# A change to a kernel

A Trainium2 kernel in raw Bass. Each change is traced through the code before it is run; then its result is given, and at the end why.

## The inputs

From the reference program:

~~~python
kernel_name = 'mk_gnn_preln_d4_gnn_r8_a6dd3f'
~~~

The reference program's inputs, by name, type and shape:

~~~text
x: float32 [6250, 64]
src: int32 [200000]
dst: int32 [200000]
edge_attr_16: float32 [200000, 16]
edge_attr_32: float32 [200000, 32]
L0_gnn_W_msg: float32 [2, 144, 128]
L0_gnn_b_msg: float32 [2, 128]
L0_gnn_W_ih: float32 [2, 192, 128]
L0_gnn_W_hh: float32 [2, 192, 64]
L0_gnn_b_ih: float32 [2, 192]
L0_gnn_b_hh: float32 [2, 192]
L1_gnn_W1: float32 [64, 128]
L1_gnn_b1: float32 [128]
L1_gnn_W2: float32 [128, 64]
L1_gnn_b2: float32 [64]
L2_gnn_W_l: float32 [64, 64]
L2_gnn_b_l: float32 [64]
L2_gnn_W_r: float32 [64, 64]
L2_gnn_W_e: float32 [16, 64]
L2_gnn_b_e: float32 [64]
L3_gnn_W1: float32 [64, 160]
L3_gnn_b1: float32 [64]
L3_gnn_W2: float32 [64, 64]
L3_gnn_b2: float32 [64]
L3_gnn_w_ih: float32 [192, 64]
L3_gnn_w_hh: float32 [192, 64]
L3_gnn_b_ih: float32 [192]
L3_gnn_b_hh: float32 [192]
~~~

## The kernel

This version passes the check below. Parts that the changes do not touch are left out, as marked.

~~~python
import concourse.bass as bass
from concourse import mybir
from contextlib import ExitStack
P = 128
N = 6250
E = 200000
H = 64
F16, F32 = 16, 32
NT = -(-N // P)
TB = 4
NB = -(-NT // TB)
NTP = NB * TB
CH = -(-E // P)
CHE = CH + 12
CHP = 13 * P
# ... lines 16 to 29 left out
SC = 6
SMAX = -(-(CH + 1) // (2 * SC))
RAW = 2 * 2 * SC
RBG = 4
RBLK = RBG * RAW
RBMAX = -(-SMAX // RBG)
EPS = 1e-5
DW = 8
WT = P // DW
NW = NT * WT
WL = 16
WK = 7
# ... lines 42 to 48 left out
DENSE = 4
# ... lines 50 to 53 left out
HX = H + 2 + E16W
# ... lines 55 to 58 left out
f16 = mybir.dt.float16
# ... lines 60 to 65 left out
AX = mybir.AxisListType.X
ds = bass.ds
def gnn(nc, D, out):
    with ExitStack() as ctx:
        def sb(name, shape, dt=f32):
            return ctx.enter_context(nc.sbuf_tensor(name, shape, dt))
        def ps(name, shape):
            return ctx.enter_context(nc.psum_tensor(name, shape, f32))
        def sem(name):
            return ctx.enter_context(nc.semaphore(name))
# ... lines 76 to 96 left out
        x = sb("x", [P, NTP, H])
        x_flat = x[:, :, :].rearrange("p t f -> p (t f)")
# ... lines 99 to 106 stand in the diff
        dinv = sb("dinv", [P, NTP])
        rcnt = sb("rcnt", [P, NTP])
        has = sb("has", [P, NTP])
        src_i = sb("src_i", [P, CHP], i32)
        dst_s = sb("dst_s", [P, CHP], i16)
        late = sb("late", [P, 2 * CHP])
        lokey = x_flat[:, CHP:2 * CHP]
        dst_i = late[:, CHP:2 * CHP].bitcast(i32)
        key_pairs = late[:, :].bitcast(f16).rearrange("p (c j) -> p c j", j=GW)
        tile_tab = sb("tile_tab", [1, NT + 1, 7], i32)
        win_tab = x_flat[0:1, 0:2 * NW].bitcast(i32).rearrange("o (t a w) -> o t a w", a=2, w=WT)
        flag = sb("flag", [1, 4], i32)
        iota_h = sb("iota_h", [P, WC], f16)
        neg_base = sb("neg_base", [P, NTP])
        pcol_i = sb("pcol_i", [P, 1], i32)
        pcol = sb("pcol", [P, 1])
# ... lines 123 to 127 left out
        zeros = sb("zeros", [P, RBLK])
# ... lines 129 to 131 left out
        W = {k: sb("sb_" + k, list(a.shape)) for k, a in D.items() if k[0] == "w"}
        scr = sb("scr", [P, 3 * CHP])
# ... lines 134 to 148 stand in the diff
        eparts_h = stat_w[:, 0:6 * SC * E16W].bitcast(bf16).rearrange(
            "p (b k j f w) -> p b k j f w", b=2, k=3, j=SC, w=2)[:, :, :, :, :, 1]
        otile = stat_w[:, 6 * SC * E16W:6 * SC * E16W + P * SC].bitcast(bf16).rearrange("p (b d j) -> p b d j", b=2, j=SC)
        visit_tab = stat_w[0:1, 0:VW * 5].bitcast(i32).rearrange("o (b a w) -> o b a w", a=5, w=4)
        group_tab = stat_w[0:1, VW * 5:VW * 5 + GL].bitcast(i32)
        ge_visit = stat_w[:, 0:VW // 2].bitcast(bf16)
        ge_here = stat_w[:, VW // 2:VW].bitcast(bf16)
        vcol = sb("vcol", [P, 4])
        vcol_h = sb("vcol_h", [P, 2], bf16)
        itiles = sb("itiles", [P, P, SC], i16)
        rowp = scr[0:1, 0:2 * P].rearrange("o (p a) -> o p a", a=2)
        rowf = scr[0:1, 2 * P:6 * P].rearrange("o (a p) -> o a p", p=P)
        rowg = scr[0:1, 10 * P:14 * P + 8].rearrange("o (a p) -> o a p", p=P + 2)[:, :, 0:P + 1]
        rowi = scr[0:1, 6 * P:10 * P].bitcast(i32).rearrange("o (a p) -> o a p", p=P)
# ... lines 163 to 176 left out
        lo_end = NT * F16 + 2 * NW + WT * P * GW // 2
        lo_words = [cand_flat[:, 0:P], cand_flat[:, P:2 * P], dif_flat[:, 0:P], dif_flat[:, P:2 * P],
                    scr[:, lo_end:lo_end + P], scr[:, lo_end + P:lo_end + 2 * P]]
        oh_lo = [a.bitcast(bf16).rearrange("p (s j) -> p s j", j=GW) for a in lo_words]
        iota_w = scr[:, NT * F16 + 2 * NW:NT * F16 + 2 * NW + WT * P * GW // 2].bitcast(f16).rearrange(
            "p (w s j) -> p w s j", w=WT, j=GW)
        last_rows = scr[:, 0:NT * F16].rearrange("p (t f) -> p t f", f=F16)
        srch = x_flat[:, 0:CHP].bitcast(i32)
# ... lines 185 to 191 stand in the diff
        rexp = dif_flat[:, RBLK:2 * RBLK]
        rmax = sb("rmax", [P, 2])
        raw0 = x_flat[:, 0:NT * RBLK // 2].bitcast(bf16)
        base = sb("base", [P, NT])
        rall = [arena[:, 8192 + k * NT * RBLK:8192 + (k + 1) * NT * RBLK].rearrange("p (t k) -> p t k", k=RBLK)
# ... lines 197 to 201 left out
        def late_part(width):
            lp[0] += width
            assert lp[0] <= 2 * CHP
            return late[:, lp[0] - width:lp[0]]
# ... lines 206 to 209 left out
        low_b = late_part(CHP // 2).bitcast(bf16)
        low_i = late[:, CHP // 2:CHP // 2 + CHP].bitcast(i32)
        row_g = late[0:1, CHP // 2 + CHP:CHP // 2 + CHP + VW]
        edge_used = [0]
        def edge_part(width):
            edge_used[0] += width
            assert edge_used[0] <= 3 * CHP
            return scr[:, edge_used[0] - width:edge_used[0]]
# ... lines 218 to 241 left out
        hT_odd = late[0:HX, 0:TB * P]
# ... lines 243 to 255 left out
        bank_z = [ps_z[0], ps_z[1], ps_t, ps_a]
        bank_w = [ps_z[0], ps_z[1], ps_t, ps_a]
# ... lines 258 to 282 stand in the diff
        s_win = sem("s_win")
        s_winf = [sem(f"s_winf{i}") for i in range(GF)]
# ... lines 285 to 312 left out
        s_ohf = [sem(f"s_ohf{b}") for b in range(2)]
        s_rawc = sem("s_rawc")
# ... lines 315 to 321 stand in the diff
        s_lgd = sem("s_lgd")
        s_hrdy = sem("s_hrdy")
# ... lines 324 to 372 left out
        def bc(ap2, n):
            return ap2.unsqueeze(2).broadcast_to([ap2.shape[0], ap2.shape[1], n])
# ... lines 375 to 377 left out
        def visits(eng, block, first, last):
            lim = [(1, NG), (0, PAD_C), (0, NT - 1), (0, NT - 1), (0, PAD_C)]
            _, vals = nc.values_load_multi_w_load_instructions(
                visit_tab[0:1, ds(block, 1), first:last, :].rearrange("o b a w -> o (b a w)"), engines=[eng.engine],
# ... lines 382 to 385 left out
        def all_visits(eng, first, last, visit):
            for n, regs in enumerate(visits(eng, 0, first, last)):
                visit(n, n, *regs)
            with eng.Fori(1, NV // 4 - 1) as i:
                for m, regs in enumerate(visits(eng, i, first, last)):
                    visit(None, m, *regs)
            for n0 in (NV // 4 * 4 - 4, NV // 4 * 4):
                for m, regs in enumerate(visits(eng, n0 // 4, first, last)):
                    if n0 + m < NV:
                        visit(n0 + m, m, *regs)
        def load_windows(eng, t, first):
            _, vals = nc.values_load_multi_w_load_instructions(
                win_tab[0:1, ds(t, 1), first:2, :].rearrange("o t a w -> o (t a w)"), engines=[eng.engine],
                min_val=0, max_val=CH, skip_runtime_bounds_check_because="chunk numbers and counts")
            lim = [(0, CH - 1), (0, GWMAX - 1)][first:]
            vals = [nc.s_assert_within(r, *lim[k // WT], skip_runtime_bounds_check_because="the search bounds it")
                    for k, r in enumerate(vals)]
            return [(k % GF, GF + k % 2, k, *vals[k::WT]) for k in range(WT)]
        def load_range(eng, t, which=(0, 1)):
            lim = [(0, CH - 1), (1, GMAX), (0, NT * GMAX), (1, SMAX), (1, RBMAX), (1, RBG), (0, CH - 1)]
            k0, k1 = which[0], which[-1] + 1
            _, vals = nc.values_load_multi_w_load_instructions(
                tile_tab[0:1, ds(t, 1), k0:k1].rearrange("o w a -> o (w a)"), engines=[eng.engine],
                min_val=0, max_val=NT * GMAX, skip_runtime_bounds_check_because="chunk numbers and counts")
# ... lines 410 to 451 stand in the diff
                sp.dma_start(a_dram[ds(t, 1), :, :].rearrange("o p c -> p (o c)"), amat_w[b]).then_inc(s_ast[b], 16)
            def stored(b):
# ... lines 454 to 463 left out
            sp.dma_start(low_i, D["dst_lin"].rearrange("(p k) -> p k", p=P)).then_inc(s_dl, 16)
            sp.dma_start(x[:, :, :], D["x_nm"].rearrange("p (t f) -> p t f", f=H)).then_inc(s_x, 16)
# ... lines 466 to 521 left out
            sp.wait_ge(s_out, 1)
            sp.sem_inc(s_out, -1)
            sp.dma_start(out, x[:, :, :].rearrange("p t f -> p (t f)")).then_inc(s_load, 16)
# ... lines 525 to 536 stand in the diff
            pool.affine_select(out=ident[:, :], in_=ident[:, :], compare_op=ALU.not_equal, fill=1.0,
                               base=0, pattern=[[-1, P]], channel_multiplier=1)
            pool.memset(ident_h[:, :], 0.0).then_inc(s_pool, 1)
            pool.wait_ge(s_pool, 1)
            pool.sem_inc(s_pool, -1)
            pool.affine_select(out=ident_h[:, :], in_=ident_h[:, :], compare_op=ALU.not_equal, fill=1.0,
                               base=0, pattern=[[-1, P]], channel_multiplier=1)
            pool.memset(zeros[:, :], 0.0)
# ... lines 545 to 551 stand in the diff
            with pool.Fori(0, NT) as t:
                lo, _, _, ng = load_range(pool, t, (0, 1, 2, 3))
                with pool.Fori(0, ng) as g:
                    c = first_chunk(pool, lo, g, 2 * SC, CH - 1)
                    for b in range(2):
                        features = e16a[:, ds(c + b * SC, SC), :]
                        pool.wait_ge(s_e3f, 1)
                        pool.sem_inc(s_e3f, -1)
                        pool.tensor_tensor(eparts[:, b, 1, :, :], features, upper(features), ALU.subtract).then_inc(s_pool, 1)
                        pool.wait_ge(s_pool, 1)
                        pool.sem_inc(s_pool, -1)
                        pool.tensor_tensor(eparts[:, b, 2, :, :], eparts[:, b, 1, :, :], eparts_h[:, b, 1, :, :],
                                           ALU.subtract).then_inc(s_e3, 1)
            pool.wait_ge(s_last, 1)
            pool.sem_inc(s_last, -1)
            for t in range(NT):
                pool.indirect_dma_start(last_rows[:, t, :], None, D["e16"],
# ... lines 569 to 571 left out
            def spread():
                pool.wait_ge(s_twd, 1)
                pool.sem_inc(s_twd, -1)
                with pool.Fori(0, NT) as t:
                    lo, ng = load_range(pool, t)
                    with pool.Fori(0, ng) as g:
                        c = first_chunk(pool, lo, g)
                        for b in range(TH):
                            pool.wait_ge(s_gf[b], 1)
                            pool.sem_inc(s_gf[b], -1)
                            pool.tensor_copy(idx_st[:, 2 * b:2 * b + 2], src_i[:, ds(c + 2 * b, 2)]).then_inc(s_idx, 1)
# ... lines 583 to 622 left out
            for g in range(NG):
                pool.wait_ge(s_free, 1)
                pool.sem_inc(s_free, -1)
                for j in range(GC):
                    pool.indirect_dma_start(
                        grow[:, g % RING, j, :], None, ptable,
                        bass.IndirectOffsetOnAxis(ap=src_i[:, g * GC + j:g * GC + j + 1], axis=0)).then_inc(s_row[g % RING], 16)
        @block.scalar
        def _(act):
# ... lines 632 to 685 left out
            act.wait_ge(s_tab, 1)
            act.sem_inc(s_tab, -1)
            act.wait_ge(s_e16, 16)
            with act.Fori(0, NT) as t:
                lo, _, _, ng, nr, n0 = load_range(act, t, (0, 1, 2, 3, 4, 5))
                def columns(g, to, at):
                    c = first_chunk(act, lo, g, 2 * SC, CH - 1)
                    for b in range(2):
                        act.wait_ge(s_e1f, 1)
                        act.sem_inc(s_e1f, -1)
                        act.copy(eparts[:, b, 0, :, :], e16a[:, ds(c + b * SC, SC), :]).then_inc(s_e1, 1)
# ... lines 697 to 710 left out
            for k in range(3):
# ... lines 712 to 714 left out
                act.copy(W[f"w_h{k}"][:, :], bank_c[k][0:HX, 0:256]).then_inc(s_wcd, 1)
# ... lines 716 to 789 left out
            def edge_rows(c, m):
                act.dma_start(dst_rows[:, m, :], low_dram[ds(c * P, GC * P)].partition_broadcast(P)).then_inc(s_db[m], 16)
# ... lines 792 to 804 left out
        def _(pe):
# ... lines 806 to 829 left out
            def edge_net():
                def new(t, m):
# ... lines 832 to 839 left out
                    for j in range(GC):
                        for p in range(3):
                            last = pe.matmul(z[:, j * H:(j + 1) * H], onehotT[:, m, j * P:(j + 1) * P],
                                             qsp[:, ds(t, 1), p * H:(p + 1) * H], start=False, stop=j == GC - 1 and p == 2)
                    last.then_inc(s_z, 1)
                def seg(m):
                    pe.wait_ge(s_rl, 1)
                    pe.sem_inc(s_rl, -1)
                    for j in range(GC):
                        last = pe.matmul(ps_d[:, m % 2, 0:3 * H], masks[:, m, :, j], msg_h[:, m, j, :, :],
                                         start=j == 0, stop=j == GC - 1)
                    last.then_inc(s_sg, 1)
# ... lines 852 to 859 left out
            def front(u, hh):
                pe.wait_ge(s_stg, 1)
                pe.sem_inc(s_stg, -1)
                if u:
                    for j in range(TB):
                        last = pe.transpose(ps_t[:, j * P:(j + 1) * P], stage[:, j, :], ident[:, :])
                if hh:
                    for j in range(TB):
                        last = pe.transpose(ps_m[0:HX, j * P:(j + 1) * P], hstage[:, j, :], ident[:, :])
                last.then_inc(s_tp, 1)
# ... lines 870 to 874 left out
            def gate_products(k, odd=False):
                g, u, hh = (ps_g_odd, uT_odd, hT_odd) if odd else (ps_g, uT, hT)
                for j in range(TB):
                    col = slice(j * P, (j + 1) * P)
                    pe.matmul(g[:, j, :], hh[:, col], W[f"w_h{k}"][:, :], start=True, stop=False)
                    last = pe.matmul(g[:, j, 0:3 * H], u[:, col], W[f"w_i{k}"][:, :], start=False, stop=True)
                last.then_inc(s_gt, 1)
# ... lines 882 to 898 left out
            def tile(k, b):
# ... lines 900 to 903 left out
                for i in range(NT):
                    last = pe.matmul(ps_z[b % 2][:, 0:3 * H], amat[b][:, i, :], hsp[k % 2][:, i, :],
                                     start=(i == 0), stop=(i == NT - 1))
                last.then_inc(s_d, 1)
# ... lines 908 to 912 left out
            def late_rows():
                pe.wait_ge(s_hst, 1)
                pe.sem_inc(s_hst, -1)
                for j in range(TB):
                    last = pe.transpose(ps_m[0:HX, j * P:(j + 1) * P], hstage[:, j, :], ident[:, :])
                last.then_inc(s_tp, 1)
            def late_products():
# ... lines 920 to 923 left out
                for j in range(TB):
                    last = pe.matmul(ps_pq[:, j, :], hT[0:H + 2, j * P:(j + 1) * P], W["w_pq"][:, :], start=True, stop=True)
                last.then_inc(s_pq, 1)
            def layer(k, first=None, second=None, hh=None, pq=False):
# ... lines 928 to 933 left out
                def gates():
# ... lines 935 to 941 left out
                    if hh is None:
                        for j in range(TB):
                            last = second(j, slice(j * P, (j + 1) * P))
                        last.then_inc(s_gt, 1)
# ... lines 946 to 987 left out
            def build_tile(t, dense=False):
                if True:
                    for i, rest, _, more in load_windows(pe, t, 1):
                        pe.wait_ge(s_winf[i], 1)
                        pe.sem_inc(s_winf[i], -1)
                        def group(u):
                            pe.wait_ge(s_wsem, 1)
                            pe.sem_inc(s_wsem, -1)
                            for j in range(GW):
                                m = pe.matmul(bank_w[i][:, 0:WC], oh_lo[u][:, :, j], oh_hi[:, u, j, :],
# ... lines 998 to 1000 left out
                        with pe.If(more):
                            with pe.Fori(0, more):
                                for u in (GF, GF + 1) if dense else (rest,):
# ... lines 1004 to 1009 stand in the diff
            pe.sem_inc(s_tab, -1)
            pe.wait_ge(s_vt, 1)
# ... lines 1012 to 1016 left out
            def stats_tile(t, i):
# ... lines 1018 to 1022 left out
                with pe.Fori(0, ng):
                    for b in range(2):
# ... lines 1025 to 1028 left out
                        for j in range(SC):
# ... lines 1030 to 1035 left out
                        for j in range(SC):
                            m = pe.matmul(sums, otile[:, b, :, j], eparts_h[:, b, :, j, :], start=False, stop=False)
                        m.then_inc(s_ohf[b], 1)
                pe.matmul(sums, zrow_h[0:1, 0:P], zrow_h[0:1, 0:3 * E16W], start=False, stop=True).then_inc(s_st, 1)
            with pe.Fori(0, NT // 2) as i:
# ... lines 1041 to 1046 stand in the diff
                pe.matmul(bank_c[k][:, 256:256 + 3 * H], W[f"w_a{k}"][:, :], W[f"w_i{k}"][:, :], start=True,
                          stop=True).then_inc(s_wc, 1)
            pe.wait_ge(s_wcd, 3)
# ... lines 1050 to 1052 left out
            with pe.Fori(0, DENSE) as t:
                build_tile(t, True)
            with pe.Fori(DENSE, NT) as t:
# ... lines 1056 to 1058 left out
            for b in range(NB):
# ... lines 1060 to 1062 left out
                for j in range(TB):
                    last = pe.transpose((ps_m, ps_acc)[b % 2][0:H, j * P:(j + 1) * P], aux[:, b * TB + j, :], ident[:, :])
                last.then_inc(s_tp, 1)
# ... lines 1066 to 1070 left out
            pe.matmul(ps_d[0:1, 0, 0:VW], vcol_h[:, 0:1], ge_visit, start=True, stop=True)
            pe.matmul(ps_d[0:1, 1, 0:VW], vcol_h[:, 1:2], ge_visit, start=True, stop=True)
            pe.matmul(ps_m[0:1, 0:GL], vcol_h[:, 1:2], ge_here[:, 0:GL], start=True, stop=True).then_inc(s_rows, 1)
# ... lines 1074 to 1078 left out
            pe.matmul(ps_m[0:1, 0:1], ones_c[:, :], lohi[:, 7:8], start=True, stop=True).then_inc(s_flag1, 1)
# ... lines 1080 to 1103 left out
        def _(v):
            def link(ins):
                ins.then_inc(s_v, 1)
                v.wait_ge(s_v, 1)
                v.sem_inc(s_v, -1)
            def block_of(buf, b):
                return buf[:, ds(b * TB, TB), :]
            def norm():
                link(v.reduce_sum(mu[:, :], x[:, :, :], AX))
                link(v.tensor_scalar(mu[:, :], mu[:, :], 1.0 / H, None, ALU.mult))
                v.tensor_tensor(pair[:, :, H:], x[:, :, :], bc(mu[:, :], H), ALU.subtract).then_inc(s_sq, 1)
# ... lines 1115 to 1161 left out
            def edge_net():
# ... lines 1163 to 1167 left out
                def turned(m):
                    v.wait_ge(s_db[m], 16)
                    v.sem_inc(s_db[m], -16)
                    v.tensor_scalar(onehotT[:, m, :], dst_rows[:, m, :], pcol[:, 0:1], None, ALU.is_equal).then_inc(s_ohT, 1)
# ... lines 1172 to 1179 left out
                def visit(n, m, g1, c2, t2, before):
# ... lines 1181 to 1198 left out
                    v.tensor_tensor(msg[:, m, :, 1, :], msg[:, m, :, 0, :], msg_h[:, m, :, 0, :], ALU.subtract).then_inc(s_v, 1)
# ... lines 1200 to 1206 left out
                    v.tensor_tensor(msg[:, m, :, 2, :], msg[:, m, :, 1, :], msg_h[:, m, :, 1, :], ALU.subtract).then_inc(s_rl, 1)
# ... lines 1208 to 1350 left out
            def split(parts, rows, rest, scale=1.0):
                v.sem_inc(s_sp1, 1)
                for t0, t1 in SPLIT:
                    v.wait_ge(s_sp2, 1)
                    v.sem_inc(s_sp2, -1)
                    v.scalar_tensor_tensor(out=rest[:, t0:t1, :], in0=rows[:, t0:t1, :], scalar=scale,
                                           in1=parts[:, t0:t1, 0:H], op0=ALU.mult, op1=ALU.subtract).then_inc(s_sp1, 1)
                for t0, t1 in SPLIT:
                    v.wait_ge(s_sp2, 1)
                    v.sem_inc(s_sp2, -1)
                    v.tensor_tensor(rest[:, t0:t1, :], rest[:, t0:t1, :], parts[:, t0:t1, H:2 * H],
                                    ALU.subtract).then_inc(s_sp1, 1)
# ... lines 1363 to 1389 left out
            def first_sums():
# ... lines 1391 to 1393 left out
                def tile(t, b):
# ... lines 1395 to 1399 left out
                    link(v.tensor_reduce(pair[:, ds(t, 1), 0:H],
                                         ps_z[b % 2][:, 0:3 * H].rearrange("p (k f) -> p f k", k=3), AX, ALU.add))
# ... lines 1402 to 1406 left out
            def build_tile(t, b, dense=False):
                v.wait_ge(s_keys, 1)
                v.sem_inc(s_keys, -1)
                for i, rest, k, lo, more in load_windows(v, t, 0):
                    def group(c, u):
                        v.wait_ge(s_woh[u], 1)
                        v.sem_inc(s_woh[u], -1)
                        v.tensor_tensor(oh_lo[u], iota_w[:, k, :, :],
                                        key_pairs[:, ds(c + b * CHP, 1), :].broadcast_to([P, P, GW]), ALU.is_equal)
# ... lines 1416 to 1420 left out
                    with v.If(more):
                        with v.Fori(0, more) as g:
                            if dense:
                                for a in range(2):
                                    group(first_chunk(v, lo + (GW + a * GW), g, 2 * GW, CHB - GW), GF + a)
# ... lines 1426 to 1433 stand in the diff
            v.tensor_scalar(cidx0[:, :], cidx[:, 0:RBMAX], float(P * 2 * SC * RBG), float(-P * 2 * SC * RBG),
# ... lines 1435 to 1445 stand in the diff
            link(v.tensor_scalar(lohi[:, 5:6], pcol[:, :], float(P // 2 - 1), None, ALU.add))
            link(v.tensor_copy(pw_i[:, 3:4], lohi[:, 5:6]))
            link(v.tensor_scalar(pw_i[:, 1:2], pw_i[:, 3:4], 23, None, ALU.logical_shift_left))
# ... lines 1449 to 1481 stand in the diff
            link(v.tensor_scalar(rowf[:, 3, :], rowf[:, 3, :], float(-(-(1 << 16) // (2 * SC))), None, ALU.mult))
            link(v.tensor_copy(rowi[:, 2, :], rowf[:, 3, :]))
            link(v.tensor_scalar(rowi[:, 0, :], rowi[:, 2, :], 16, None, ALU.arith_shift_right))
            link(v.tensor_copy(rowf[:, 0, :], rowi[:, 0, :]))
            link(v.tensor_scalar(rowf[:, 2, :], rowf[:, 2, :], float(GC - 1), None, ALU.add))
# ... lines 1487 to 1490 left out
            link(v.tensor_scalar(rowf[:, 3, :], rowf[:, 0, :], float(RBG - 1), None, ALU.add))
            link(v.tensor_copy(rowi[:, 2, :], rowf[:, 3, :]))
            link(v.tensor_scalar(rowi[:, 3, :], rowi[:, 2, :], 2, None, ALU.arith_shift_right))
# ... lines 1494 to 1510 stand in the diff
                link(v.tensor_scalar(rowi[:, 3, :], rowi[:, 2, :], 14, None, ALU.arith_shift_right))
                link(v.tensor_copy(to, rowi[:, 3, :]))
            here, last, ahead = rowg[:, 1, 0:P], rowg[:, 3, 1:], rowg[:, 3, 0:P]
            sixths(here, rowp[:, :, 0])
            link(v.tensor_scalar(rowf[:, 3, :], rowp[:, :, 1], 1.0, -1.0, ALU.max, ALU.add))
            v.memset(rowg[:, 3, 0:1], -1.0)
            v.memset(rowf[:, 1, :], 1.0)
            sixths(last, rowf[:, 3, :])
            link(v.tensor_tensor(last, last, here, ALU.max))
            v.tensor_tensor(rowg[:, 2, 0:P], ahead, here, ALU.subtract)
            link(v.tensor_tensor(rowf[:, 2, :], last, here, ALU.subtract))
            link(v.tensor_tensor_scan(rowf[:, 3, :], rowf[:, 2, :], rowf[:, 1, :], 0.0, ALU.add, ALU.add))
            link(v.scalar_tensor_tensor(out=rowg[:, 0, 0:P], in0=rowf[:, 3, :], scalar=-1.0, in1=rowf[:, 2, :],
                                        op0=ALU.add, op1=ALU.subtract))
            link(v.tensor_scalar(rowg[:, 2, 0:NT], rowg[:, 2, 0:NT], 1.0, None, ALU.add))
# ... lines 1526 to 1532 stand in the diff
                v.sem_inc(s_st, -1)
                v.tensor_reduce(aux[:, ds(t, 1), 0:E16W], ps_d[:, i, 0:3 * E16W].rearrange("p (k f) -> p f k", k=3),
                                AX, ALU.add).then_inc(s_stf[i], 1)
                v.tensor_copy(base[:, ds(t, 1)], cidx[:, ds(lo, 1)])
                with v.If(v.snap(nr - 1)):
# ... lines 1538 to 1540 left out
                    with v.Fori(1, nr) as r:
                        link(v.tensor_scalar(rkey_i, raw[:, ds(r * RBLK, RBLK)].bitcast(i32), 23, None,
                                             ALU.logical_shift_right))
                        link(v.tensor_copy(rexp, rkey_i))
                        link(v.scalar_tensor_tensor(out=rsel, in0=rexp, scalar=cidx0[:, ds(r, 1)], in1=rkey,
                                                    op0=ALU.add, op1=ALU.add))
                        link(v.scalar_tensor_tensor(out=rsel, in0=rexp, scalar=1.0,
                                                    in1=rsel, op0=ALU.is_ge, op1=ALU.mult))
                        link(v.reduce_max(rmax[:, 1:2], rsel, AX))
                        link(v.tensor_tensor(rmax[:, 0:1], rmax[:, 0:1], rmax[:, 1:2], ALU.max))
                    link(v.tensor_scalar(last_f[:, ds(t, 1)], rmax[:, 0:1], cidx[:, ds(lo, 1)], None, ALU.add))
            def stats_tile(t, before_it):
                lo, _, _, ng, nr = load_range(v, t, (0, 1, 2, 3, 4))
                link(v.tensor_scalar(itiles[:, :, :], itiles[:, :, :], float(P), None, ALU.add))
                def group(g):
                    c = first_chunk(v, lo, g, 2 * SC, CH - 1)
                    for b in range(2):
# ... lines 1558 to 1561 left out
                        v.tensor_tensor(otile[:, b, :, :], dst_s[:, ds(c + b * SC, SC)].unsqueeze(1).broadcast_to([P, P, SC]),
                                        itiles[:, :, :], ALU.is_equal).then_inc(s_oh, 1)
                group(0)
                before_it()
                with v.If(v.snap(nr - 1)):
                    with v.Fori(1, nr) as r:
                        link(v.tensor_copy(raw[:, ds(r * RBLK, RBLK)], zeros[:, :]))
# ... lines 1569 to 1576 left out
            with v.Fori(0, NT // 2) as i:
                stats_tile(i * 2 + 1, lambda: stats_end(i * 2, 0))
                stats_tile(i * 2 + 2, lambda: stats_end(i * 2 + 1, 1))
# ... lines 1580 to 1586 stand in the diff
            v.tensor_scalar(ge_visit, iota_h[:, 0:VW], vcol[:, 0:1], None, ALU.is_ge)
            v.tensor_scalar(ge_here, iota_h[:, 0:VW], vcol[:, 1:2], None, ALU.is_ge).then_inc(s_ge, 1)
            link(v.tensor_copy(rall[0], raw0.rearrange("p (t k) -> p t k", k=RBLK)))
            link(v.tensor_scalar(rall[1].bitcast(i32), rall[0].bitcast(i32), 23, None, ALU.logical_shift_right))
            link(v.tensor_copy(rall[0], rall[1].bitcast(i32)))
            link(v.tensor_tensor(rall[1], rall[0], rkey.unsqueeze(1).broadcast_to([P, NT, RBLK]), ALU.add))
            link(v.scalar_tensor_tensor(out=rall[1], in0=rall[0], scalar=1.0, in1=rall[1], op0=ALU.is_ge, op1=ALU.mult))
            link(v.reduce_max(rstd[:, 0:NT], rall[1], AX))
# ... lines 1595 to 1601 stand in the diff
            v.wait_ge(s_sqd, 1)
            v.sem_inc(s_sqd, -1)
# ... lines 1604 to 1608 left out
            link(v.tensor_scalar(last_f[:, :], last_f[:, :], 0.0, float(E - 1), ALU.max, ALU.min))
            link(v.tensor_copy(last_i[:, :], last_f[:, :]))
            v.sem_inc(s_last, 1)
            v.tensor_scalar(dsub, dst_i, 3, 26, ALU.bitwise_and, ALU.logical_shift_left)
            link(v.tensor_scalar(dsel, dst_i[:, 0:CHB], 2, 1, ALU.logical_shift_right, ALU.bitwise_and))
            link(v.tensor_scalar(dsub, dsub, ONES_F, None, ALU.bitwise_or))
            link(v.tensor_tensor(dst_word[:, :, 1], dsub_f[:, 0:CHB], dsel, ALU.mult))
            v.tensor_scalar(srch, src_i[:, :], P - 1, None, ALU.bitwise_and)
            link(v.tensor_tensor(dst_word[:, :, 0], dsub_f[:, 0:CHB], dst_word[:, :, 1], ALU.subtract))
            link(v.tensor_scalar(dsub, dst_i, 3, None, ALU.logical_shift_right))
            link(v.tensor_scalar(lokey, dsub, float(P), None, ALU.mult))
            link(v.tensor_tensor(lokey, lokey, srch, ALU.add))
            link(v.tensor_scalar(srch, src_i[:, :], 7, None, ALU.logical_shift_right))
            for w in range(WT):
                v.tensor_scalar(iota_w[:, w, :, :], bc(iota_h[:, 0:P], GW), float(w * P), None, ALU.add)
# ... lines 1624 to 1635 stand in the diff
            with v.Fori(0, DENSE // 2) as i:
                build_tile(i * 2, 0, True)
                build_tile(i * 2 + 1, 1, True)
            with v.Fori(DENSE // 2, NT // 2) as i:
# ... lines 1640 to 1644 left out
            link(v.tensor_tensor(aux[:, 0:NT, 32:32 + F16], last_rows, bc(has[:, 0:NT], F16), ALU.mult))
            link(v.tensor_copy(aux[:, :, 48:49], has[:, :].unsqueeze(2)))
            v.memset(aux[:, :, 49:50], 1.0).then_inc(s_stg, 1)
# ... lines 1648 to 1654 left out
            link(v.reduce_max(lohi[:, 6:7], ored, AX))
            v.tensor_scalar(lohi[:, 7:8], lohi[:, 6:7], 1.0, None, ALU.min).then_inc(s_or, 1)
# ... lines 1657 to 1719 left out
def kernel(**inputs):
# ... lines 1721 to 1723 left out
    I = {k: np.asarray(a) for k, a in inputs.items()}
    def edges(a, pad):
# ... lines 1726 to 1770 left out
    D = {k: nc.dram_tensor("in_" + k, a.shape, mybir.dt.from_np(a.dtype), kind="ExternalInput").ap()
# ... lines 1772 to 1777 left out
~~~

## The check

Each version is built for the chip and then run in the instruction-level simulator with its race detector on. The run must end, and the outputs must be finite and agree with the reference within bounds. A version can fail by a data race, a semaphore race, a deadlock, NaN or inf, wrong values, a read of memory that it has not written, or a refusal by the build. The simulator fills memory that was never written with NaN and refuses most reads of bytes that still belong to an earlier tile.

## Change 1, to the kernel above

~~~diff
--- before.py
+++ after.py
@@ -99,8 +99,6 @@
         h = sb("h", [P, NTP, H])
         aux = h
         h_flat = h[:, :, :].rearrange("p t f -> p (t f)")
-        cmin = h_flat[:, 0:CHP]
-        cmax = h_flat[:, CHP:2 * CHP]
         deg = sb("deg", [P, NTP])
         mu = sb("mu", [P, NTP])
         rstd = sb("rstd", [P, NTP])
@@ -134,15 +132,11 @@
         hsp = [a.bitcast(bf16).rearrange("p (t f) -> p t f", f=3 * H) for a in (scr[:, 0:NT * 3 * H // 2], hsp_odd)]
         raw = scr[:, 0:2 * CHP]
         cidx_i = scr[:, 0:CHP].bitcast(i32)
-        cpick = scr[:, CHP:2 * CHP]
-        cidx_f = scr[:, 0:CHP]
         cidx = scr[:, 2 * CHP:3 * CHP]
         mm13 = sb("mm13", [P, 2, 13])
         mu4 = sb("mu4", [P, TB])
         rstd4 = sb("rstd4", [P, TB])
         lohi = sb("lohi", [P, 8])
-        wlohi = sb("wlohi", [P, WK, 2])
-        wedge = sb("wedge", [P, 2, WK])
         onehot = sb("onehot", [P, GC, P], bf16)
         stat_w = sb("stat_w", [P, VW * 5 + GL])
         eparts = stat_w[:, 0:6 * SC * E16W].rearrange("p (b k j f) -> p b k j f", b=2, k=3, j=SC)
@@ -185,7 +179,11 @@
         dsub = lokey.bitcast(i32)
         dsub_f = lokey
         dsel = dst_word[:, :, 0].bitcast(i32)
-        roww = scr[0:1, NT * F16:NT * F16 + 2 * NW]
+        bound_words = [a[:, k * (NW // 2):(k + 1) * (NW // 2)] for a, n in ((scr, 8), (stat_w, 4), (late, 4)) for k in range(n)]
+        bounds = [a.bitcast(bf16) for a in bound_words]
+        edges = x_flat[:, NT * RBLK // 2:NT * RBLK // 2 + NW // 2].bitcast(f16)
+        first_row = late[0:1, 0:NW]
+        end_row = late[0:1, NW:2 * NW]
         rkey_i = cand_flat[:, 0:RBLK].bitcast(i32)
         rkey = cand_flat[:, RBLK:2 * RBLK]
         rsel = dif_flat[:, 0:RBLK]
@@ -258,25 +256,19 @@
         bank_c = [ps_t, ps_a, ps_m]
         table = nc.dram_tensor("table", (NT * P, 3 * H), bf16).ap()
         ptable = nc.dram_tensor("ptable", (NT * P, H), f32).ap()
-        wlohi_dram = nc.dram_tensor("wlohi_dram", (P * WK, 2), f32).ap()
         a_dram = nc.dram_tensor("a_dram", (NT, P, TC // 4), f32).ap()
-        mm_dram = nc.dram_tensor("mm_dram", (2, CHP), f32).ap()
         low_dram = nc.dram_tensor("low_dram", (CHP * P,), bf16).ap()
-        lohi_dram = nc.dram_tensor("lohi_dram", (P, 2), f32).ap()
         s_x = sem("s_x")
         s_load = sem("s_load")
         s_cst = sem("s_cst")
         s_cst2 = sem("s_cst2")
         s_mm = sem("s_mm")
-        s_mmd = sem("s_mmd")
-        s_mmb = sem("s_mmb")
-        s_lh = sem("s_lh")
-        s_lhd = sem("s_lhd")
-        s_lhr = sem("s_lhr")
+        s_dst = sem("s_dst")
+        s_edge = sem("s_edge")
+        s_zero = sem("s_zero")
+        s_bnd = sem("s_bnd")
+        s_bndf = sem("s_bndf")
         s_tab = sem("s_tab")
-        s_wl = sem("s_wl")
-        s_wld = sem("s_wld")
-        s_wlr = sem("s_wlr")
         s_wsem = sem("s_wsem")
         s_keys = sem("s_keys")
         s_woh = [sem(f"s_woh{i}") for i in range(GS)]
@@ -315,7 +307,6 @@
         s_rawz = sem("s_rawz")
         s_raw0 = sem("s_raw0")
         s_st = sem("s_st")
-        s_st2 = sem("s_st2")
         s_stf = [sem("s_stf0"), sem("s_stf1")]
         s_last = sem("s_last")
         s_lg = sem("s_lg")
@@ -410,42 +401,24 @@
             return [nc.s_assert_within(vals[k - k0], *lim[k], skip_runtime_bounds_check_because="the search bounds it")
                     for k in which]
         consts = [k for k in D if k[0] == "w"]
-        n_load = 3 + len(consts)
+        n_load = len(consts)
         dst_cm = arena[:, 0:13 * P].bitcast(i32)
         consts = [k for k in D if k[0] == "w"]
-        n_load = 3 + len(consts)
+        n_load = len(consts)
         SPLIT = [(0, 13), (13, 26), (26, 39), (39, NT)]
         PT_B = 8
         PT_SPLIT = [(0, PT_B * TB), (PT_B * TB, NT)]
         block = ctx.enter_context(nc.Block())
         @block.sync
         def _(sp):
-            sp.dma_start(src_i[:, :], D["srcT"]).then_inc(s_load, 16)
-            sp.dma_start(dst_i[:, :], D["dstT"]).then_inc(s_load, 16)
-            sp.dma_start(dst_cm, D["dst_lin"].rearrange("(p k) -> p k", p=P)).then_inc(s_load, 16)
-            for k in consts:
-                sp.dma_start(W[k][:, :], D[k]).then_inc(s_load, 16)
+            sp.dma_start(dst_cm, D["dst_lin"].rearrange("(p k) -> p k", p=P)).then_inc(s_dst, 16)
+            sp.dma_start(dst_i[:, :], D["dstT"]).then_inc(s_edge, 16)
+            sp.dma_start(src_i[:, :], D["srcT"]).then_inc(s_edge, 16)
             sp.wait_ge(s_mm, 1)
             sp.sem_inc(s_mm, -1)
             sp.dma_start(arena[:, :], D["e16p"]).then_inc(s_e16, 16)
-            sp.dma_start(mm_dram.rearrange("a (p k) -> p a k", p=P), mm13[:, :, :]).then_inc(s_mmd, 16)
-            sp.wait_ge(s_mmd, 16)
-            sp.dma_start(cmin, mm_dram[0, :].partition_broadcast(P)).then_inc(s_mmb, 16)
-            sp.dma_start(cmax, mm_dram[1, :].partition_broadcast(P)).then_inc(s_mmb, 16)
-            sp.wait_ge(s_lh, 1)
-            sp.sem_inc(s_lh, -1)
-            sp.dma_start(lohi_dram, lohi[:, 0:2]).then_inc(s_lhd, 16)
-            sp.wait_ge(s_lhd, 16)
-            sp.dma_start(rowp[:, :, :], lohi_dram.rearrange("(o p) a -> o p a", o=1)).then_inc(s_lhr, 16)
-            sp.wait_ge(s_tab, 1)
-            sp.sem_inc(s_tab, -1)
-            sp.wait_ge(s_wl, 1)
-            sp.sem_inc(s_wl, -1)
-            sp.dma_start(wlohi_dram.rearrange("(p k) a -> p k a", k=WK), wlohi[:, :, :]).then_inc(s_wld, 16)
-            sp.wait_ge(s_wld, 16)
-            sp.wait_ge(s_st2, 1)
-            sp.sem_inc(s_st2, -1)
-            sp.dma_start(roww, wlohi_dram[0:NW, :].rearrange("(o w) a -> o (w a)", o=1)).then_inc(s_wlr, 16)
+            for k in consts:
+                sp.dma_start(W[k][:, :], D[k]).then_inc(s_load, 16)
             def store(t, b):
                 sp.wait_ge(s_at[b], 1)
                 sp.sem_inc(s_at[b], -1)
@@ -525,12 +498,14 @@
             sp.wait_ge(s_load, 16 * (n_load + 1))
         @block.gpsimd
         def _(pool):
+            pool.memset(vcol_h[:, 0:1], 1.0)
+            pool.iota(pcol_i[:, :], [[0, 1]], base=0, channel_multiplier=1)
+            pool.iota(cidx_i, [[1, CHP]], base=1, channel_multiplier=0)
+            pool.iota(rkey_i.rearrange("p (k o) -> p k o", o=2), [[P, RBLK // 2], [0, 2]], base=1,
+                      channel_multiplier=0).then_inc(s_cst, 1)
             for s in (s_gtf, s_rzf, *s_rawf, *s_ohf, *s_stf, s_accf, s_df, *s_gf, *s_seg, *s_woh, *s_winf, *s_atf, *s_alf, s_qf):
                 pool.sem_inc(s, 1)
             pool.sem_inc(s_df, 1)
-            pool.iota(pcol_i[:, :], [[0, 1]], base=0, channel_multiplier=1)
-            pool.iota(cidx_i, [[1, CHP]], base=1, channel_multiplier=0)
-            pool.iota(rkey_i.rearrange("p (k o) -> p k o", o=2), [[P, RBLK // 2], [0, 2]], base=1, channel_multiplier=0)
             pool.memset(ident[:, :], 0.0).then_inc(s_pool, 1)
             pool.wait_ge(s_pool, 1)
             pool.sem_inc(s_pool, -1)
@@ -545,7 +520,8 @@
             pool.memset(zrow_h[:, :], 0.0)
             pool.memset(ones_c[:, :], 1.0)
             pool.memset(flag[:, :], 0)
-            pool.memset(lohi[:, :], 0.0).then_inc(s_cst, 1)
+            pool.memset(aux[:, :, :], 0.0)
+            pool.memset(raw0, 0.0).then_inc(s_zero, 1)
             pool.wait_ge(s_tab, 1)
             pool.sem_inc(s_tab, -1)
             pool.wait_ge(s_e16, 16)
@@ -1004,6 +980,15 @@
                                     group(u)
                         pe.matmul(bank_w[i][:, 0:1], zrow_h[0:1, 0:P], zrow_h[:, 0:1], start=False,
                                   stop=True).then_inc(s_win, 1)
+            pe.wait_ge(s_cst, 1)
+            for k in range(13):
+                pe.wait_ge(s_bnd, k + 1)
+                for a in range(2):
+                    for half in range(2):
+                        m = pe.matmul(bank_w[2 * a + half][0:1, 0:NW // 2], vcol_h[:, 0:1],
+                                      bounds[k % 8 * 2 + a][:, half * (NW // 2):(half + 1) * (NW // 2)],
+                                      start=k == 0, stop=k == 12)
+                m.then_inc(s_bndf, 1)
             pe.wait_ge(s_cst2, 1)
             pe.sem_inc(s_cst2, -1)
             pe.wait_ge(s_tab, 1)
@@ -1041,6 +1026,7 @@
                 stats_tile(i * 2, 0)
                 stats_tile(i * 2 + 1, 1)
             stats_tile(NT - 1, 0)
+            pe.wait_ge(s_load, 16 * n_load)
             for k in range(3):
                 pe.matmul(bank_c[k][0:HX, 0:256], ident[0:HX, 0:HX], W[f"w_h{k}"][:, :], start=True, stop=False)
                 pe.matmul(bank_c[k][0:HX, 0:3 * H], W[f"w_x{k}"][:, :], W[f"w_i{k}"][:, :], start=False, stop=True)
@@ -1426,8 +1412,18 @@
                             else:
                                 group(first_chunk(v, lo + GW, g, GW, CHB - GW), rest)
             v.wait_ge(s_cst, 1)
-            v.wait_ge(s_load, 16 * n_load)
             link(v.tensor_copy(cidx, cidx_i))
+            v.tensor_scalar(edges, cidx[:, 0:NW], float(DW), float(-DW), ALU.mult, ALU.add)
+            v.wait_ge(s_dst, 16)
+            v.tensor_reduce(mm13[:, 0, :], dst_cm.rearrange("p (k e) -> p k e", e=P), AX, ALU.min)
+            link(v.tensor_reduce(mm13[:, 1, :], dst_cm.rearrange("p (k e) -> p k e", e=P), AX, ALU.max))
+            v.sem_inc(s_mm, 1)
+            link(v.tensor_scalar(mm13[:, 0, :], mm13[:, 0, :], float(1 - DW), None, ALU.add))
+            for k in range(13):
+                if k >= 8:
+                    v.wait_ge(s_bndf, k - 7)
+                v.tensor_scalar(bounds[k % 8 * 2], edges, mm13[:, 1, k:k + 1], None, ALU.is_gt)
+                v.tensor_scalar(bounds[k % 8 * 2 + 1], edges, mm13[:, 0, k:k + 1], None, ALU.is_ge).then_inc(s_bnd, 1)
             v.tensor_scalar(iota_h[:, :], cidx[:, 0:WC], -1.0, None, ALU.add)
             v.tensor_scalar(tbase[:, :], cidx[:, 0:NTP], float(P), float(-P), ALU.mult, ALU.add)
             v.tensor_scalar(neg_base[:, :], cidx[:, 0:NTP], float(-WT * P), float(WT * P), ALU.mult, ALU.add)
@@ -1435,11 +1431,9 @@
                             ALU.mult, ALU.add)
             v.tensor_copy(pcol[:, :], pcol_i[:, :])
             v.tensor_copy(rkey, rkey_i)
-            v.tensor_copy(itiles[:, :, :], bc(cidx[:, 0:P], SC))
-            link(v.tensor_copy(dst_s[:, :], dst_i))
-            link(v.tensor_scalar(itiles[:, :, :], itiles[:, :, :], float(-(P + 1)), None, ALU.add))
-            v.tensor_reduce(mm13[:, 0, :], dst_cm.rearrange("p (k e) -> p k e", e=P), AX, ALU.min)
-            v.tensor_reduce(mm13[:, 1, :], dst_cm.rearrange("p (k e) -> p k e", e=P), AX, ALU.max).then_inc(s_mm, 1)
+            link(v.tensor_copy(itiles[:, :, :], bc(cidx[:, 0:P], SC)))
+            v.tensor_scalar(itiles[:, :, :], itiles[:, :, :], float(-(P + 1)), None, ALU.add)
+            v.tensor_scalar(cidx, cidx, float(P), float(-P), ALU.mult, ALU.add)
             link(v.tensor_copy(pw_i[:, 0:1], pcol_i[:, :]))
             link(v.tensor_scalar(pw_i[:, 2:3], pcol_i[:, :], 1, None, ALU.bitwise_and))
             link(v.tensor_copy(lohi[:, 4:5], pw_i[:, 2:3]))
@@ -1449,33 +1443,16 @@
             link(v.tensor_tensor(pwf[:, 1:2], pw_i[:, 1:2].bitcast(f32), lohi[:, 4:5], ALU.mult))
             link(v.tensor_tensor(pwf[:, 0:1], pw_i[:, 1:2].bitcast(f32), pwf[:, 1:2], ALU.subtract))
             v.tensor_copy(pw[:, :], pwf[:, :]).then_inc(s_cst2, 1)
-            link(v.tensor_scalar(lohi[:, 2:3], pcol[:, :], float(P), None, ALU.mult))
-            link(v.tensor_scalar(lohi[:, 3:4], lohi[:, 2:3], float(P - 1), None, ALU.add))
-            for k in range(WK):
-                last = v.tensor_scalar(wedge[:, 0, k:k + 1], pcol[:, :], float(WK * DW), float(k * DW), ALU.mult, ALU.add)
-            link(last)
-            link(v.tensor_scalar(wedge[:, 1, :], wedge[:, 0, :], float(DW - 1), None, ALU.add))
-            v.wait_ge(s_mmb, 32)
-            for k in range(WK):
-                link(v.scalar_tensor_tensor(out=cpick, in0=cmin, scalar=wedge[:, 1, k:k + 1], in1=cidx,
-                                            op0=ALU.is_le, op1=ALU.mult))
-                link(v.reduce_max(wlohi[:, k, 1:2], cpick, AX))
-            link(v.scalar_tensor_tensor(out=cpick, in0=cmin, scalar=lohi[:, 3:4], in1=cidx,
-                                        op0=ALU.is_le, op1=ALU.mult))
-            link(v.reduce_max(lohi[:, 1:2], cpick, AX))
-            link(v.tensor_scalar(cidx, cidx, -1.0, float(CHP + 1), ALU.mult, ALU.add))
-            for k in range(WK):
-                link(v.scalar_tensor_tensor(out=cpick, in0=cmax, scalar=wedge[:, 0, k:k + 1], in1=cidx,
-                                            op0=ALU.is_ge, op1=ALU.mult))
-                link(v.reduce_max(wlohi[:, k, 0:1], cpick, AX))
-            link(v.tensor_scalar(wlohi[:, :, 0], wlohi[:, :, 0], -1.0, float(CHP), ALU.mult, ALU.add))
-            v.tensor_scalar(wlohi[:, :, 0], wlohi[:, :, 0], float(CH - 1), None, ALU.min).then_inc(s_wl, 1)
-            link(v.scalar_tensor_tensor(out=cpick, in0=cmax, scalar=lohi[:, 2:3], in1=cidx,
-                                        op0=ALU.is_ge, op1=ALU.mult))
-            link(v.reduce_max(lohi[:, 0:1], cpick, AX))
-            link(v.tensor_scalar(lohi[:, 0:1], lohi[:, 0:1], -1.0, float(CHP), ALU.mult, ALU.add))
-            v.tensor_scalar(lohi[:, 0:1], lohi[:, 0:1], float(CH - 1), None, ALU.min).then_inc(s_lh, 1)
-            v.wait_ge(s_lhr, 16)
+            v.wait_ge(s_edge, 32)
+            v.tensor_copy(dst_s[:, :], dst_i)
+            v.wait_ge(s_bndf, 13)
+            for half in range(2):
+                cols = slice(half * (NW // 2), (half + 1) * (NW // 2))
+                v.tensor_scalar(first_row[:, cols], bank_w[half][0:1, 0:NW // 2], float(CH - 1), None, ALU.min)
+                v.tensor_copy(end_row[:, cols], bank_w[2 + half][0:1, 0:NW // 2])
+            link(v.memset(rowp[:, :, :], 0.0))
+            v.tensor_copy(rowp[:, 0:NT, 0], first_row.rearrange("o (t w) -> o t w", w=WT)[:, :, 0])
+            link(v.tensor_copy(rowp[:, 0:NT, 1], end_row.rearrange("o (t w) -> o t w", w=WT)[:, :, WT - 1]))
             link(v.tensor_tensor(rowf[:, 2, :], rowp[:, :, 1], rowp[:, :, 0], ALU.subtract))
             link(v.tensor_scalar(rowf[:, 2, :], rowf[:, 2, :], 1.0, None, ALU.max))
             link(v.tensor_scalar(rowf[:, 3, :], rowf[:, 2, :], float(2 * SC - 1), None, ALU.add))
@@ -1494,17 +1471,16 @@
             link(v.memset(rowf[:, 1, :], 0.0))
             link(v.tensor_tensor_scan(rowf[:, 3, :], rowf[:, 2, :], rowf[:, 1, :], 0.0, ALU.add, ALU.add))
             link(v.memset(tile_tab[:, :, :], 0))
-            v.memset(raw0, 0.0)
             v.memset(last_f[:, :], 0.0)
             v.tensor_scalar(tile_tab[:, 0:NT, 5], rowf[:, 0, 0:NT], float(RBG), None, ALU.min)
             v.tensor_copy(tile_tab[:, 0:NT, 3], rowi[:, 0, 0:NT])
-            link(v.tensor_scalar(cidx, cidx, float(-P), float(P * CHP), ALU.mult, ALU.add))
             v.tensor_copy(tile_tab[:, 0:NT, 0], rowp[:, 0:NT, 0])
             v.tensor_copy(tile_tab[:, 0:NT, 1], rowi[:, 1, 0:NT])
             v.tensor_copy(tile_tab[:, 1:NT + 1, 2], rowf[:, 3, 0:NT])
             v.tensor_copy(tile_tab[:, 0:NT - 1, 6], rowp[:, 1:NT, 0])
             link(v.tensor_copy(tile_tab[:, 0:NT, 4], rowi[:, 3, 0:NT]))
-            v.sem_inc(s_tab, 4)
+            v.wait_ge(s_zero, 1)
+            v.sem_inc(s_tab, 3)
             def sixths(to, of):
                 link(v.tensor_scalar(rowf[:, 2, :], of, float(-(-(1 << 14) // GC)), None, ALU.mult))
                 link(v.tensor_copy(rowi[:, 2, :], rowf[:, 2, :]))
@@ -1526,7 +1502,9 @@
             v.memset(rowg[:, 2, NT:P], 0.0)
             link(v.memset(rowg[:, 0, NT:P], FAR))
             v.sem_inc(s_vt, 1)
-            link(v.memset(aux[:, :, :], 0.0))
+            link(v.tensor_tensor(end_row, end_row, first_row, ALU.subtract))
+            link(v.tensor_scalar(end_row, end_row, 1.0, -1.0, ALU.max, ALU.add))
+            link(v.tensor_scalar(end_row[:, 0:DENSE * WT], end_row[:, 0:DENSE * WT], 2.0, None, ALU.add))
             def stats_end(t, i):
                 lo, _, _, _, nr = load_range(v, t, (0, 1, 2, 3, 4))
                 v.wait_ge(s_st, 1)
@@ -1580,7 +1558,6 @@
             stats_end(NT - 1, 0)
             v.wait_ge(s_raw0, 1)
             v.sem_inc(s_raw0, -1)
-            v.memset(vcol_h[:, 0:1], 1.0)
             v.tensor_scalar(itiles[:, :, :], itiles[:, :, :], float(-P * (NT - 1)), None, ALU.add)
             link(v.tensor_copy(vcol[:, 0:3], ps_acc[:, 0:3]))
             v.tensor_copy(vcol_h[:, 1:2], vcol[:, 2:3])
@@ -1595,7 +1572,6 @@
             link(v.tensor_tensor(rstd[:, 0:NT], rstd[:, 0:NT], base[:, :], ALU.add))
             link(v.tensor_tensor(last_f[:, 0:NT], last_f[:, 0:NT], rstd[:, 0:NT], ALU.max))
             link(v.tensor_scalar(last_f[:, :], last_f[:, :], float(-(P // 2)), None, ALU.add))
-            v.sem_inc(s_st2, 1)
             link(v.tensor_copy(deg[:, :], aux[:, :, F16]))
             link(v.tensor_scalar(dinv[:, :], deg[:, :], 1.0, None, ALU.add))
             v.reciprocal(dinv[:, :], dinv[:, :]).then_inc(s_sq, 1)
@@ -1624,12 +1600,8 @@
             for a in range(0, CHB, CHB // 4):
                 link(v.tensor_tensor(src_hot[:, a:a + CHB // 4, :], bc(srch[:, a:a + CHB // 4], NT),
                                      iota_h[:, 0:NT].unsqueeze(1).broadcast_to([P, CHB // 4, NT]), ALU.is_equal))
-            v.wait_ge(s_wlr, 16)
-            rw = roww.rearrange("o (w a) -> o w a", a=2)
-            link(v.tensor_tensor(rw[:, :, 1], rw[:, :, 1], rw[:, :, 0], ALU.subtract))
-            link(v.tensor_scalar(rw[:, :, 1], rw[:, :, 1], 1.0, -1.0, ALU.max, ALU.add))
-            link(v.tensor_scalar(rw[:, 0:DENSE * WT, 1], rw[:, 0:DENSE * WT, 1], 2.0, None, ALU.add))
-            link(v.tensor_copy(win_tab.rearrange("o t a w -> o t w a"), rw.rearrange("o (t w) a -> o t w a", w=WT)))
+            v.tensor_copy(win_tab[:, :, 0, :], first_row.rearrange("o (t w) -> o t w", w=WT))
+            link(v.tensor_copy(win_tab[:, :, 1, :], end_row.rearrange("o (t w) -> o t w", w=WT)))
             v.tensor_scalar(win_tab[:, 0:DENSE, 1, :], win_tab[:, 0:DENSE, 1, :], 2, None, ALU.arith_shift_right)
             link(v.tensor_scalar(win_tab[:, DENSE:, 1, :], win_tab[:, DENSE:, 1, :], 1, None, ALU.arith_shift_right))
             v.sem_inc(s_build, 2)
~~~

### Trace

1. Hunks in order.
   - `cmin`/`cmax` over `h_flat` go. `cpick`, `cidx_f`, `wlohi`, `wedge` go.
   - `roww` goes. Sixteen `bound_words` (scr 8, stat_w 4, late 4), `edges` in x_flat, and `first_row`/`end_row` in late row 0 arrive.
   - Three DRAM scratch tensors and their semaphores go. `s_dst`, `s_edge`, `s_zero`, `s_bnd`, `s_bndf` arrive; `s_st2` goes.
   - SP: `n_load = len(consts)`, loads reordered, round trips removed, its `s_tab` wait removed.
   - Pool: `s_cst` moves to the early iotas. The vcol_h, aux and raw0 memsets are added, with `s_zero`; the lohi memset goes.
   - PE: 13 rounds of four matmuls into `bank_w[0..3]`, then a `s_load` wait before the weight products.
   - Vector: `edges`, the comparisons and the rows from PSUM are added, cidx scaling is changed, `s_tab` goes 4 to 3, and `win_tab` is filled from the two rows.

2. Sizes. NT = 49, WT = 16, NW = 784, so each word block is 392 words or 784 bf16. CHP = 1664. The scr blocks cover words 0..3135, `cidx` starts at 3328, and `cidx_i` is 0..1663. Does the first comparison destroy `cidx_i` too early? `link(v.tensor_copy(cidx, cidx_i))` has finished first. The late blocks cover 0..1567 and `dst_i` starts at 1664, so the `dst_i` DMA touches none. The stat_w blocks need 1568 words of `VW * 5 + GL`. VW and GL are defined in omitted lines. With six chunks per group NG is 261, and visits number about NG + NT, so VW near 312 gives at least 1560 and GL at least 261 more. This is enough.

3. `edges` sits at x_flat words 2352..2743 of 3328 (RBLK = 96, 49*96/2 = 2352). Pool's `memset(raw0, 0.0)` covers 0..2351, so the two are disjoint. The values are 0, 8, ..., 6264; fp16 represents multiples of 4 exactly up to 8192, so all are exact.

4. Are `edges` and `mm13` complete before the comparisons? `edges` and the min reduce are unlinked, but `link(v.tensor_reduce(mm13[:, 1, :]...` waits on a later instruction of the same queue. VectorE is strict FIFO, so both earlier writes are covered. The shift by `1 - DW` is linked. `v.sem_inc(s_mm, 1)` follows the link, so SP's `e16p` DMA overwrites `dst_cm` only after both reduces.

5. The ring of 8 pairs.
   - k = 0 writes bounds 0 and 1, and `s_bnd` becomes 1. PE waits 1, issues four matmuls and `s_bndf` becomes 1.
   - k = 7 uses bounds 14 and 15.
   - k = 8 reuses 0 and 1 after `wait_ge(s_bndf, 1)`, when PE has finished round 0.
   - k = 12 waits for 5, and its pair 8 and 9 was read in round 4, whose increment makes 5.
   
   Neither semaphore is decremented, and each has one producer. The increment on each round's second comparison or last matmul covers the earlier ones, since Vector is FIFO and matmuls complete in program order. No cycle: PE needs only `s_cst`, which Pool gives unconditionally, and `s_bnd`.

6. Matmul legality and PSUM. lhsT is `[P,1]` bf16 and rhs `[P,392]` bf16, out `[1,392]` fp32: 1568 bytes, under one 2 KiB bank. Are the banks wide enough? They serve `bank_w[i][:, 0:WC]`, and `NT * DW` is 392, the natural width of that product; the WC line is left out. Each output is its own bank, so per the Trainium skill's PSUM page the `start` at k == 0 clears only its own bank's bits, and rounds 1..12 accumulate. Vector reads only after `wait_ge(s_bndf, 13)`. PE's next bank work is behind `s_tab`, given after linked Vector instructions that follow these reads. No collision.

7. Values. Partition p, column k is chunk 13p + k, and 13*128 = CHP covers all chunks. The old first chunk was the lowest c with cmax >= edge; the new one counts cmax < edge, identical for sorted dst. The printed reduce layout agrees with the old DRAM row order. The old end was the highest 1-based c with cmin <= edge + 7; the new one counts `edge >= cmin - 7`, again identical. The cap at CH-1 remains on the first. Sums of ones are exact in fp32. Tile t takes the first of window 16t and the end of window 16t+15, matching t*P and t*P+127.

8. Rows 49..127 of rowp are now 0. Can they leak? `tile_tab` takes only 0:NT and `rowp[:, 1:NT, 0]`. Scans are prefix sums, so later entries do not reach earlier ones. In rowg, row 2 is zeroed from NT and row 0 is FAR there. Row 1 keeps a changed value and reaches `ge_here`, but its product has weight `vcol_h[:, 1:2]`, taken from row 2, which is 0. This closes.

9. cidx scaling. Old: (CHP+1-c)*(-P) + P*CHP = P*c - P. New: P*c - P directly. Its unscaled readers (edges, iota_h, tbase, neg_base, cidx0, itiles) all come earlier on Vector, and the itiles copy is linked before the in-place updates.

10. `s_cst` is now early. Which Pool results does it cover? vcol_h, pcol_i, cidx_i and rkey_i: each Q7 core takes instructions in order and completion needs all eight, so all four are covered. vcol_h column 0 is what PE reads, and PE waits on `s_cst`. The ident, zeros, zrow_h, ones_c, flag, aux and raw0 writes are covered by `s_zero`, which Vector awaits before `v.sem_inc(s_tab, 3)`. PE and Scalar pass `s_tab` before their printed stats work. Could Vector touch zeros, aux or raw0 earlier? Its first uses are in the stats loop or after it, later.

11. Counts. `s_tab` consumers are Pool, Scalar and PE: three. SP's `s_st2`, `s_wl` and `s_lh` waits leave with their increments. `s_edge` is awaited at its full 32, `s_dst` at 16, so no partial DMA count is trusted. PE waits `16 * n_load` before reading W, and Scalar's W copy follows PE's products. SP's final count is n_load + 1, including the output.

12. Do first_row and end_row survive until win_tab? `rowp`, `rowf`, `rowi` and `rowg` are in scr, so rowp's memset spares them. `dst_s` only reads late. key_pairs, hT_odd and low_b share late; keys need `lokey`, and no printed signal falls between `lokey` and `s_build`, which follows win_tab. The placement of dst_word is left out; at about 2*CHB words it could not fit in late beside the live dst_i. win_tab overwrites srch after the linked src_hot reads. Its two copies finish before the shifts, the second being linked.

13. Weighing. No fault is found in ordering, counts, values or legality. The riskiest new access is the long life of `first_row`/`end_row` in late; it closes at the win_tab copies before `v.sem_inc(s_build, 2)`. Next is ring reuse, closed by `v.wait_ge(s_bndf, k - 7)`. Omitted lines leave a small residue. The forecast is that the version passes.

Verdict before the run: it passes the check (chance of passing: 88 in 100).

### Result

The version passed the check. It also gave the right result on a Trainium2 chip.

## Why change 1 passed

A near version failed with a data race:

~~~text
RaceCondition: Single-core race (core 0)
READ(vcol_h) without proper synchronization with prior op WRITE(vcol_h) which is Pool instruction #9, but this READ is only synchronized with Pool instructions through #8.
Prior Instruction I-680 :  PL Memset out=[dt.bfloat16@vcol_h_set:[[2, 128], [1, 1]]] mode=Const constant=16256 
Current Instruction I-7880 :  PE Matmult wait:S[s_bnd]>=1 out=[dt.float32@ps_zz_set:[[1024, 1], [1, 392]]] in=[dt.bfloat16@scr_set:[[9984, 128], [1, 392]], dt.bfloat16@vcol_h_set:[[2, 128], [1, 1]]] start_tensor_calc=True stop_tensor_calc=False tile_size=(128, 32) tile_position=(0, 0) 
  Fil
~~~

From that version to this one:

~~~diff
--- before.py
+++ after.py
@@ -265,4 +265,5 @@
         s_mm = sem("s_mm")
         s_dst = sem("s_dst")
+        s_edge = sem("s_edge")
         s_zero = sem("s_zero")
         s_bnd = sem("s_bnd")
@@ -401,8 +402,8 @@
                     for k in which]
         consts = [k for k in D if k[0] == "w"]
-        n_load = 2 + len(consts)
+        n_load = len(consts)
         dst_cm = arena[:, 0:13 * P].bitcast(i32)
         consts = [k for k in D if k[0] == "w"]
-        n_load = 2 + len(consts)
+        n_load = len(consts)
         SPLIT = [(0, 13), (13, 26), (26, 39), (39, NT)]
         PT_B = 8
@@ -412,6 +413,6 @@
         def _(sp):
             sp.dma_start(dst_cm, D["dst_lin"].rearrange("(p k) -> p k", p=P)).then_inc(s_dst, 16)
-            sp.dma_start(dst_i[:, :], D["dstT"]).then_inc(s_load, 16)
-            sp.dma_start(src_i[:, :], D["srcT"]).then_inc(s_load, 16)
+            sp.dma_start(dst_i[:, :], D["dstT"]).then_inc(s_edge, 16)
+            sp.dma_start(src_i[:, :], D["srcT"]).then_inc(s_edge, 16)
             sp.wait_ge(s_mm, 1)
             sp.sem_inc(s_mm, -1)
@@ -498,9 +499,9 @@
         @block.gpsimd
         def _(pool):
+            pool.memset(vcol_h[:, 0:1], 1.0)
             pool.iota(pcol_i[:, :], [[0, 1]], base=0, channel_multiplier=1)
             pool.iota(cidx_i, [[1, CHP]], base=1, channel_multiplier=0)
             pool.iota(rkey_i.rearrange("p (k o) -> p k o", o=2), [[P, RBLK // 2], [0, 2]], base=1,
                       channel_multiplier=0).then_inc(s_cst, 1)
-            pool.memset(vcol_h[:, 0:1], 1.0)
             for s in (s_gtf, s_rzf, *s_rawf, *s_ohf, *s_stf, s_accf, s_df, *s_gf, *s_seg, *s_woh, *s_winf, *s_atf, *s_alf, s_qf):
                 pool.sem_inc(s, 1)
@@ -1443,5 +1444,5 @@
             link(v.tensor_tensor(pwf[:, 0:1], pw_i[:, 1:2].bitcast(f32), pwf[:, 1:2], ALU.subtract))
             v.tensor_copy(pw[:, :], pwf[:, :]).then_inc(s_cst2, 1)
-            v.wait_ge(s_load, 32)
+            v.wait_ge(s_edge, 32)
             v.tensor_copy(dst_s[:, :], dst_i)
             v.wait_ge(s_bndf, 13)
~~~

The easiest place to break is PE's earlier read of `vcol_h[:, 0:1]`. It is now the stationary operand of all 52 boundary matmuls (13 rounds of 4), and Pool writes it instead of Vector.

PE's only direct wait on Pool there is `pe.wait_ge(s_cst, 1)`, and that increment sits on the `rkey_i` iota. In this version `pool.memset(vcol_h[:, 0:1], 1.0)` stands ahead of the three iotas. The increment therefore comes after it in Pool order and covers it.

The near version had the memset just after the iota that carries `.then_inc(s_cst, 1)`. Its message says the same: the write is Pool instruction #9 (I-680), while PE's matmul (I-7880) is ordered only through #8. The wait shown, `s_bnd`>=1, adds nothing for the memset, because Vector's own `v.wait_ge(s_cst, 1)` reaches no further into Pool.

The deciding rule comes from the code and the message: a wait on an increment carried by a compute instruction covers the producer's compute instructions up to the one that carries the increment, not those after it. The near version also still had the two edge loads on `s_load`, shared with the weights, and waited there for only 32. The message does not name that, and this version waits on `s_edge` for its full 32.

The trace in hindsight. The forecast was right. Step 10 decided it: it lists vcol_h, pcol_i, cidx_i and rkey_i under the `s_cst` increment and ties PE's read to PE's own wait. The near version's message confirms that this coverage is what mattered. Step 11 closed the partial-count risk through `s_edge` at 32. 

Step 2 rested on a guess for VW and GL, step 6 took the bank width from the omitted WC, and step 12 guessed the placement of dst_word. Step 12 also did not test `low_i`, whose words 832 to 2495 of late overlap `end_row` at 784 to 1567; the lines before that DMA are left out. The pass in the simulator settles these doubts for the checker, and the correct chip result agrees.

To carry over. When an initialising write moves to another engine and its reader gets an earlier use, check that the write stands at or before the instruction carrying the increment that the reader waits on.
